# A change to a kernel

A Trainium2 kernel in raw Bass. Each change is traced through the code before it is run; then its result is given, and at the end why.

## The inputs

From the reference program:

~~~python
kernel_name = 'mk_cond_resid_d4_seqx_r4_1d0675'
~~~

The reference program's inputs, by name, type and shape:

~~~text
x: float32 [32, 256, 256]
cond_512: float32 [32, 128]
L0_cond_down_project: float32 [256, 64]
L0_cond_down_gamma: float32 [128, 64]
L0_cond_down_beta: float32 [128, 64]
L0_cond_up_project: float32 [64, 256]
L0_cond_up_gamma: float32 [128, 256]
L0_cond_up_beta: float32 [128, 256]
L1_cond_weight: float32 [256, 256]
L1_cond_bias: float32 [256]
L1_cond_affine_w: float32 [256, 128]
L1_cond_affine_b: float32 [256]
L2_cond_k_aff_w: float32 [256, 128]
L2_cond_k_aff_b: float32 [256]
L2_cond_k_w: float32 [256, 256]
L2_cond_k_b: float32 [256]
L2_cond_o_aff_w: float32 [256, 128]
L2_cond_o_aff_b: float32 [256]
L2_cond_o_w: float32 [256, 256]
L2_cond_o_b: float32 [256]
L3_cond_W_dec: float32 [128, 7710]
L3_cond_b_dec: float32 [7710]
L3_cond_V: float32 [30, 256]
~~~

## The kernel

This version passes the check below. Parts that the changes do not touch are left out, as marked.

~~~python
from contextlib import ExitStack
import numpy as np
import concourse.bass as bass
from concourse import mybir
F32 = mybir.dt.float32
ALU = mybir.AluOpType
ACT = mybir.ActivationFunctionType
AX = mybir.AxisListType
P = 128
C = 2
H, DH = 16, 16
G = 8
NG = 32
NQ = 4
NC = 4
CLAMP = 256.0
EPS = 1e-8
SETUP = 11392
UNROLL = 6
PA_STYLE1, PA_STYLEK, PA_DEMOD1, PA_N = 0, 2, 4, 6
PB_STYLEO, PB_DEMODO, PB_ULAST, PB_U = 0, 2, 4, 5
def build(nc, xT, condT, from_cond, w3T, columns, dproj, uproj, kb, wdec, bdec, bdec_last, vmat, ident, outT):
    B, _, _, S = xT.shape
    D = C * P
    HID = uproj.shape[0]
    K = vmat.shape[0]
    CD = condT.shape[0]
    GAIN = float(np.float32(1.0) / np.sqrt(CD).astype(np.float32))
    SCALE = 1.0 / float(np.sqrt(DH))
    KP = HID // 2 + 2
    PB_N = PB_U + C * KP
    NROW = 2 * HID + 2 * D + D
    R_DG, R_DB, R_UG, R_UB, R_DK = 0, HID, 2 * HID, 2 * HID + D, 2 * HID + 2 * D
    W = C * S
    assert W == 512 and S == 2 * P and D == H * DH
    with ExitStack() as ctx:
        def sb(name, shape, dt=F32):
            return ctx.enter_context(nc.sbuf_tensor(name, shape, dt))
        def psum(name):
            return ctx.enter_context(nc.psum_tensor(name, [P, W], F32))
        def sem(name):
            return ctx.enter_context(nc.semaphore(name))
        rows_dram = nc.dram_tensor("rows_dram", [B, NROW], F32).ap()
        cond = sb("cond", [CD, B])
# ... lines 45 to 52 left out
        idn = sb("idn", [P, P])
        pa_all, pb_all = sb("pa_all", [P, B, PA_N]), sb("pb_all", [P, B, PB_N])
# ... lines 55 to 58 left out
        xin = sb("xin", [P, 2, W])
# ... lines 60 to 64 left out
        am = sb("am", [P, 2 * W])
        pair = sb("pair", [P, 2])
# ... lines 67 to 69 left out
        su = sb("su", [P, SETUP])
        sc, ex, pr, on, ot, zz, xo0 = (su[:, (D + 1) * K + W * n:(D + 1) * K + W * (n + 1)] for n in range(7))
# ... lines 72 to 74 left out
        at = (D + 1) * K
        wds = su[:, 0:at]
        fcs = su[0:CD, at:at + 5 * D + 2 * HID]
        afs = [fcs[:, n * D:(n + 1) * D] for n in range(3)]
        at += 5 * D + 2 * HID
        rows = su[0:B, at:at + NROW]
        at += NROW
        rk0, rk1 = su[0:B, at:at + D], su[0:B, at + D:at + 2 * D]
        at += 2 * D
        def setup_columns(at, n):
            return su[:, at:at + n * C * B].rearrange("p (n c b) -> p n c b", n=n, c=C)
        sty, sty2 = setup_columns(at, 3), setup_columns(at + 3 * C * B, 3)
        at += 6 * C * B
        dem, dt1, dt2 = (setup_columns(at + 2 * C * B * n, 2) for n in range(3))
        assert at + 6 * C * B <= SETUP
        gbd, gbu = fcs[:, 3 * D:3 * D + 2 * HID], fcs[:, 3 * D + 2 * HID:]
        ps_h, ps_f, ps_1, ps_k = (psum(n) for n in ("ps_h", "ps_f", "ps_1", "ps_k"))
        ps_o = ps_k
        ps_g = ctx.enter_context(nc.psum_tensor("ps_g", [P, 4, W], F32))
        ps_s, ps_a, ps_t, ps_l = (ps_g[:, n, :] for n in range(4))
        ps_p = ps_t
        LOW, LOWP = slice(HID, HID + K), slice(HID, HID + KP)
        ld_cond, ld_w3, ld_small = sem("ld_cond"), sem("ld_w3"), sem("ld_small")
        ld_gamma, ld_wdec = sem("ld_gamma"), [sem("ld_wdec0"), sem("ld_wdec1")]
        bc0_ready, bc1_ready = sem("bc0_ready"), sem("bc1_ready")
        rows_out = sem("rows_out")
        x_in = [sem("x_in0"), sem("x_in1")]
        bc_in = [sem("bc_in0"), sem("bc_in1")]
        out_st = [sem("out_st0"), sem("out_st1")]
        bk_in, bv_in, vx_in = ([sem(n + "0"), sem(n + "1")] for n in ("bk_in", "bv_in", "vx_in"))
        zero_m, zero_k, zero_v = sem("zero_m"), sem("zero_k"), sem("zero_v")
        su_pe, su_act, su_dve = sem("su_pe"), sem("su_act"), sem("su_dve")
        dec_done, dec_turned, dec_out = sem("dec_done"), sem("dec_turned"), sem("dec_out")
        pa_ready, pb_ready, w1_ready, wo_ready = sem("pa_ready"), sem("pb_ready"), sem("w1_ready"), sem("wo_ready")
        wd_half, wu_half, wk_half = sem("wd_half"), sem("wu_half"), sem("wk_half")
        wd_ready, wu_ready, wk_ready = sem("wd_ready"), sem("wu_ready"), sem("wk_ready")
        down_done, up_done, l1_done, key_done = sem("down_done"), sem("up_done"), sem("l1_done"), sem("key_done")
        hid_ready, x1_ready, y1_ready, yc_ready, x2_ready = (
            sem("hid_ready"), sem("x1_ready"), sem("y1_ready"), sem("yc_ready"), sem("x2_ready"))
        kx_ready, ct_ready, km_ready, vt_ready = sem("kx_ready"), sem("ct_ready"), sem("km_ready"), sem("vt_ready")
        s_done, max_ready, sd_ready, ex_ready = sem("s_done"), sem("max_ready"), sem("sd_ready"), sem("ex_ready")
        sum_ready, inv_ready, pr_ready = sem("sum_ready"), sem("inv_ready"), sem("pr_ready")
        p_done, am_ready = sem("p_done"), sem("am_ready")
        av_done, on_ready, t_done, ot_ready = sem("av_done"), sem("on_ready"), sem("t_done"), sem("ot_ready")
        o_done, z_ready, x3_ready = sem("o_done"), sem("z_ready"), sem("x3_ready")
        r_done, rr_ready, l3_done, xo_ready = sem("r_done"), sem("rr_ready"), sem("l3_done"), sem("xo_ready")
        def after(eng, s, b, per=1):
            if isinstance(b, int) and b < 0:
                return
            eng.wait_ge(s, (b + 1) * per if per > 1 else b + 1)
        def pair_count(b, par):
            return (b - par) * 8 + 16
        def quarters_count(b, slot):
            return (b - slot) * (8 * NQ) + 16 * NQ
        N_SMALL = 7
        SU_STY, SU_STY2, SU_VARK, SU_ROWS, SU_VAR1, SU_DEMOD1, SU_VARO, SU_DEMODO, SU_PAIR, SU_LAST = 1, 2, 3, 7, 8, 13, 14, 19, 20, 21
        SA_SQK, SA_SQ, SA_ROOTK, SA_ROWS, SA_STY, SA_PA0, SA_ROOT1, SA_ROOTO = 1, 2, 3, 4, 5, 6, 7, 8
        SP_STY, SP_BC0, SP_VARK, SP_ROWS, SP_VAR1, SP_BC1, SP_DK, SP_VARO, SP_LAST = 1, 2, 3, 4, 5, 6, 7, 8, 9
        FIRST, LAST = 8, 26
        assert (LAST - FIRST) % UNROLL == 0 and LAST + 5 < B
        def has(b):
            return not isinstance(b, int) or 0 <= b < B
        def steps(eng, step):
            for i in range(-4, FIRST):
                step(i, i % UNROLL)
            with eng.Fori(FIRST, LAST - UNROLL + 1, UNROLL) as i:
                for j in range(UNROLL):
                    step(i + j, (FIRST + j) % UNROLL)
            for i in range(LAST, B + 2):
                step(i, i % UNROLL)
        block = ctx.enter_context(nc.Block())
        @block.sync
        def _(sp):
            sp.dma_start(cond[:, :], condT).then_inc(ld_cond, 16)
            sp.dma_start(fcs[:, 0:3 * D], from_cond[:, 0:3 * D]).then_inc(ld_cond, 16)
            sp.dma_start(cols[:, :, :], columns).then_inc(ld_cond, 16)
            sp.dma_start(w3s[:, :, :, :], w3T).then_inc(ld_w3, 16)
            small = [(dpj[:, :, :], dproj), (upj[:, :], uproj), (kbr[:, :], kb.to_broadcast([P, D])),
                     (bds[:, :, :], bdec), (bdl[LOW, :], bdec_last), (vms[LOW, :], vmat), (idn[:, :], ident)]
            assert len(small) == N_SMALL
            sp.wait_ge(zero_m, 1)
            for dst, src in small:
                sp.dma_start(dst, src).then_inc(ld_small, 16)
            sp.dma_start(xin[:, 0, :], xT[0].rearrange("p c s -> p (c s)")).then_inc(x_in[0], 16)
            sp.dma_start(xin[:, 1, :], xT[1].rearrange("p c s -> p (c s)")).then_inc(x_in[1], 16)
            sp.wait_ge(su_act, SA_ROWS)
            sp.dma_start(rows_dram[:, 0:R_DK], rows[:, 0:R_DK]).then_inc(rows_out, 16)
            sp.wait_ge(su_dve, SU_ROWS)
            sp.dma_start(rows_dram[:, R_DK:], rows[:, R_DK:]).then_inc(rows_out, 16)
            sp.wait_ge(rows_out, 32)
            for b in (2, 3):
                after(sp, wd_ready, b - 2)
                after(sp, wu_ready, b - 2)
                sp.dma_start(bc[:, b - 2, :], rows_dram[b:b + 1, :].to_broadcast([P, NROW])).then_inc(bc_in[b - 2], 16)
            def keys_to_diagonal(b, slot):
                after(sp, ct_ready, b)
                after(sp, s_done, b - 2)
                for q in range(NQ):
                    sp.dma_start(bk[32 * q:32 * q + 32, slot, q, :], ct[32 * q:32 * q + 32, :]).then_inc(bk_in[slot], 16)
            def values_to_rows(b, slot):
                after(sp, vt_ready, b)
                if b >= 2:
                    sp.wait_ge(bv_in[slot], quarters_count(b - 2, slot))
                for a in range(2):
                    for n in range(2):
                        sp.dma_start(vx[n:P:2, slot, a * D:(a + 1) * D], vt[a:P:2, slot, n * D:(n + 1) * D]).then_inc(vx_in[slot], 16)
            def values_to_diagonal(b, slot):
                sp.wait_ge(vx_in[slot], quarters_count(b, slot))
                after(sp, av_done, b - 2)
                for q in range(NQ):
                    sp.dma_start(bv[32 * q:32 * q + 32, slot, q, :], vx[32 * q:32 * q + 32, slot, :]).then_inc(bv_in[slot], 16)
            sp.wait_ge(zero_k, 1)
            sp.wait_ge(zero_v, 1)
            keys_to_diagonal(0, 0)
            values_to_rows(0, 0)
# ... lines 190 to 195 left out
        def _(pe):
# ... lines 197 to 204 left out
            pe.matmul(ps_f[:, 0:2 * HID], first, gbd, start=True, stop=True)
            pe.matmul(ps_1[:, :], first, gbu, start=True, stop=True).then_inc(su_pe, 1)
            pe.wait_ge(su_act, SA_SQK)
            pe.wait_ge(su_dve, SU_STY2)
            for c in range(C):
                mm = pe.matmul(ps_g[0:B, 0, 0:D], sty2[:, 1, c, :], x3[:, 0, c * D:(c + 1) * D],
                               start=(c == 0), stop=(c == C - 1))
            mm.then_inc(su_pe, 1)
            pe.matmul(ps_g[0:B, 1, 0:2 * HID], cond[:, :], gbd, start=True, stop=True)
            pe.matmul(ps_g[0:B, 2, :], cond[:, :], gbu, start=True, stop=True).then_inc(su_pe, 1)
            pe.wait_ge(su_act, SA_SQ)
            pe.wait_ge(ld_small, 16 * N_SMALL)
            def second_scales():
                pe.wait_ge(su_act, SA_ROWS)
                pe.matmul(ps_g[:, 2, 0:2 * HID], second, gbd, start=True, stop=True)
                pe.matmul(ps_l, second, gbu, start=True, stop=True).then_inc(su_pe, 1)
            def first_key_demodulations():
                pe.wait_ge(su_dve, SU_ROWS)
                for b in range(2):
                    mm = pe.matmul(ps_g[:, 0, b * D:(b + 1) * D], idn[0:B, b:b + 1].to_broadcast([B, P]), rows[:, R_DK:R_DK + D],
                                   start=True, stop=True)
                mm.then_inc(su_pe, 1)
            def variances(out, n, sq):
                for o in range(C):
                    for c in range(C):
                        mm = pe.matmul(out[:, o * B:(o + 1) * B], sq[:, c * D + o * P:c * D + (o + 1) * P], sty2[:, n, c, :],
                                       start=(c == 0), stop=(c == C - 1), skip_group_check=True)
                mm.then_inc(su_pe, 1)
            def decoder(part):
                pe.wait_ge(ld_wdec[part // 2], 16)
                c, k0 = part // 2, (part % 2) * (K // 2)
                after(pe, dec_turned, part - 2)
                of_feature = wds[:, c * P * K:(c + 1) * P * K].rearrange("p (q f k) -> p q k f", q=4, k=K)
                for q in range(4):
                    mm = pe.matmul(ps_g[32 * q:32 * q + 32, 1 + part % 2 * 2, 0:K // 2 * 32], cond[:, :],
                                   of_feature[:, q, k0:k0 + K // 2, :], start=True, stop=True, skip_group_check=True)
                mm.then_inc(dec_done, 1)
            def decoder_last():
                pe.matmul(ps_h[LOW, 0:B], wds[:, D * K:(D + 1) * K], cond[:, :], start=True, stop=True,
                          skip_group_check=True).then_inc(su_pe, 1)
            def last_row(b):
                return min(b, B - 1) if isinstance(b, int) else b
            def down_and_l3_in(b, par, b3, slot):
                if has(b):
                    after(pe, wd_ready, b)
                    pe.wait_ge(x_in[par], pair_count(b, par))
                    after(pe, hid_ready, b - 1)
                if has(b3):
# ... lines 253 to 255 left out
                for c in range(C):
# ... lines 257 to 261 left out
                    if has(b3):
                        mm = pe.matmul(ps_h[LOWP, 0:S], pb[:, slot, PB_U + c * KP:PB_U + (c + 1) * KP], x3[:, slot, c * S:(c + 1) * S],
                                       start=(c == 0), stop=(c == C - 1), skip_group_check=True)
                        if c == C - 1:
                            mm.then_inc(r_done, 1)
            def up_and_l3_out(b, b3):
                if has(b):
                    after(pe, wu_ready, b)
                    after(pe, hid_ready, b)
                    after(pe, x1_ready, b - 1)
                if has(b3):
                    after(pe, rr_ready, b3)
                    after(pe, xo_ready, b3 - 1)
                for c in range(C):
                    if has(b):
                        mm = pe.matmul(ps_f[:, c * S:(c + 1) * S], wu[:, c * P:(c + 1) * P], hid[:, :],
                                       start=True, stop=True, skip_group_check=True)
                        if c == C - 1:
                            mm.then_inc(up_done, 1)
                    if has(b3):
                        mm = pe.matmul(ps_l[:, c * S:(c + 1) * S], vms[LOWP, c * P:(c + 1) * P], rr[LOWP, :],
                                       start=True, stop=True, skip_group_check=True)
                        if c == C - 1:
                            mm.then_inc(l3_done, 1)
            def l1(b):
                after(pe, w1_ready, b)
                after(pe, x1_ready, b)
                after(pe, y1_ready, b - 1)
                for o in range(C):
                    for c in range(C):
                        mm = pe.matmul(ps_1[:, o * S:(o + 1) * S], w1[:, c, o * P:(o + 1) * P],
                                       x1[:, c * S:(c + 1) * S], start=(c == 0), stop=(c == C - 1),
                                       skip_group_check=True)
                mm.then_inc(l1_done, 1)
            def key(b, slot, par):
                after(pe, wk_ready, b)
                after(pe, x2_ready, b)
                after(pe, kx_ready, b - 1)
                after(pe, z_ready, b - 4)
                for a in range(2):
                    for c in range(C):
                        mm = pe.matmul(ps_k[:, a * D:(a + 1) * D], x2[:, slot, c * S + a * P:c * S + (a + 1) * P],
                                       wk[:, par, c, :], start=(c == 0), stop=(c == C - 1), skip_group_check=True)
                mm.then_inc(key_done, 1)
            def scores(b, slot):
                after(pe, km_ready, b)
                pe.wait_ge(bk_in[slot], quarters_count(b, slot))
                after(pe, sd_ready, b - 1)
                out = ps_s.rearrange("p (m q r j) -> p m r q j", q=NQ, r=2, j=H)
                for m in range(NC):
                    for r in range(2):
                        for c in range(NC):
                            g = r * 16 + c * NC + m
                            mm = pe.matmul(out[32 * c:32 * c + 32, m, r], km[:, 2 * H * g:2 * H * (g + 1)],
                                           bk[:, slot, :, H * g:H * g + H], start=True, stop=True, skip_group_check=True)
                mm.then_inc(s_done, 1)
            def turn_probs(b):
                after(pe, pr_ready, b)
                after(pe, ot_ready, b - 1)
                for n in range(W // P):
                    mm = pe.transpose(ps_p[:, n * P:(n + 1) * P], pr[:, n * P:(n + 1) * P], idn[:, :])
                mm.then_inc(p_done, 1)
            def attend(b, slot):
                pe.wait_ge(bv_in[slot], quarters_count(b, slot))
                after(pe, am_ready, b)
                after(pe, on_ready, b - 1)
                for m in range(NC):
                    for a in range(2):
                        for c in range(NC):
                            g = m * 8 + c * 2 + a
                            v = a * 16 + c * NC + m
                            at = (m * 2 + a) * NQ * DH
                            mm = pe.matmul(ps_a[32 * c:32 * c + 32, at:at + NQ * DH], am[:, 2 * H * g:2 * H * (g + 1)],
                                           bv[:, slot, :, DH * v:DH * v + DH], start=True, stop=True, skip_group_check=True)
                mm.then_inc(av_done, 1)
            def turn(b):
                after(pe, on_ready, b)
                after(pe, am_ready, b)
                for c in range(C):
                    tokens = ps_t[:, c * S:(c + 1) * S].rearrange("p (t r m) -> p r m t", t=G, r=2)
                    for r in range(2):
                        mm = pe.transpose(tokens[:, r], on[:, r * D + c * P:r * D + (c + 1) * P], idn[:, :])
                mm.then_inc(t_done, 1)
            def out_proj(b, par):
                after(pe, wo_ready, b)
                after(pe, ot_ready, b)
                after(pe, z_ready, b - 1)
                after(pe, kx_ready, last_row(b + 3))
                for o in range(C):
                    for c in range(C):
                        mm = pe.matmul(ps_o[:, o * S:(o + 1) * S], wo[:, par, c, o * P:(o + 1) * P],
                                       ot[:, c * S:(c + 1) * S], start=(c == 0), stop=(c == C - 1),
                                       skip_group_check=True)
                mm.then_inc(o_done, 1)
            def fill(i, j):
                down_and_l3_in(i + 4, j % 2, i - 2, j % 2)
                if i == -4:
                    variances(ps_k, 0, x2[:, 0, :])
                up_and_l3_out(i + 4, i - 2)
                if has(i + 1):
                    scores(i + 1, (j + 1) % 2)
                if has(i + 3):
                    key(i + 3, (j + 3) % UNROLL, (j + 1) % 2)
                if i == -4:
                    second_scales()
                l1(i + 4)
                if i == -4:
                    first_key_demodulations()
                    pe.wait_ge(bc1_ready, 2)
                    variances(ps_l, 2, x2[:, 1, :])
                if has(i + 1):
                    decoder(0)
                    decoder(1)
                    decoder_last()
                    turn_probs(i + 1)
            def step(i, j):
                if i == B:
                    out_proj(i - 1, (j + 1) % 2)
                if i == 2:
                    pe.wait_ge(su_dve, SU_LAST)
                if has(i + 4) or has(i - 2):
                    down_and_l3_in(i + 4, j % 2, i - 2, j % 2)
                if has(i + 1):
                    scores(i + 1, (j + 1) % 2)
                if i == 0:
                    decoder(2)
                    decoder(3)
                    pe.wait_ge(dec_turned, 3)
                if has(i - 1) and i < B:
                    out_proj(i - 1, (j + 1) % 2)
                if has(i):
                    attend(i, j % 2)
                if has(i + 4) or has(i - 2):
                    up_and_l3_out(i + 4, i - 2)
                if has(i + 3):
                    key(i + 3, (j + 3) % UNROLL, (j + 1) % 2)
                if has(i):
                    turn(i)
                if has(i + 4):
                    l1(i + 4)
                if has(i + 1):
                    turn_probs(i + 1)
            for i in range(-4, 0):
                fill(i, i % UNROLL)
            for i in range(0, B + 2):
                step(i, i % UNROLL)
        @block.scalar
        def _(act):
# ... lines 410 to 413 left out
            act.activation(x2[:, 1, :], wos[:, :, :].rearrange("p c d -> p (c d)"), ACT.Square).then_inc(su_act, 1)
            act.dma_start(wds[:, 0:P * K], wdec[:, 0:P * K]).then_inc(ld_wdec[0], 16)
            act.wait_ge(su_pe, SP_BC0)
            act.copy(bc[:, 0, 0:2 * HID], ps_f[:, 0:2 * HID])
            act.copy(bc[:, 0, R_UG:R_UG + 2 * D], ps_1[:, :]).then_inc(bc0_ready, 1)
            act.wait_ge(su_dve, SU_VARK)
            act.activation(rk1[:, :], rk0[:, :], ACT.Sqrt).then_inc(su_act, 1)
            act.wait_ge(su_pe, SP_ROWS)
            act.copy(rows[:, 0:2 * HID], ps_g[0:B, 1, 0:2 * HID])
            act.copy(rows[:, R_UG:R_UG + 2 * D], ps_g[0:B, 2, :]).then_inc(su_act, 1)
            def put_styles():
                act.wait_ge(su_dve, SU_STY)
                act.copy(pa_all[:, :, PA_STYLE1:PA_STYLE1 + 2].rearrange("p b c -> p c b"), sty[:, 0, :, :])
                act.copy(pa_all[:, :, PA_STYLEK:PA_STYLEK + 2].rearrange("p b c -> p c b"), sty[:, 1, :, :])
                act.copy(pb_all[:, :, PB_STYLEO:PB_STYLEO + 2].rearrange("p b c -> p c b"), sty[:, 2, :, :]).then_inc(su_act, 1)
                act.wait_ge(su_act, SA_STY)
                act.copy(pa[:, 0:PA_DEMOD1], pa_all[:, 0, 0:PA_DEMOD1]).then_inc(su_act, 1)
            def put_demodulation():
                act.wait_ge(su_dve, SU_DEMOD1)
                act.copy(pa[:, PA_DEMOD1:], pa_all[:, 0, PA_DEMOD1:]).then_inc(pa_ready, 1)
            def root(n, su):
                act.wait_ge(su_dve, su)
                act.activation(dt1[:, n, :, :], dem[:, n, :, :], ACT.Sqrt).then_inc(su_act, 1)
            def load_x(b, par):
                after(act, x1_ready, b - 2)
                act.dma_start(xin[:, par, :], xT[bass.ds(b, 1), :, :, :].rearrange("o p c s -> p (o c s)")).then_inc(x_in[par], 16)
            def load_bc(b, par):
                after(act, wk_ready, b - 2)
# ... lines 442 to 444 left out
            def store(b, par):
                after(act, xo_ready, b)
                act.dma_start(outT[bass.ds(b, 1), :, :, :].rearrange("o p c s -> p (o c s)"), xo[par]).then_inc(out_st[par], 16)
            def pair_keys(b):
                if isinstance(b, int) and b == 0:
                    act.wait_ge(su_dve, SU_PAIR)
                after(act, ct_ready, b)
                after(act, s_done, b - 1)
                for x in range(2):
                    ins = act.activation(km[:, :].rearrange("p (u x h) -> p x u h", x=2, h=H)[:, x], ct[:, :].rearrange("p (u h) -> p u h", h=H), ACT.Copy, scale=pair[:, x:x + 1])
                ins.then_inc(km_ready, 1)
            def put_parameters(b):
                after(act, wk_ready, b - 1)
                after(act, y1_ready, b - 1)
                if isinstance(b, int) and b == 0:
                    act.wait_ge(su_act, SA_PA0)
                else:
                    act.copy(pa[:, :], pa_all[:, bass.ds(b, 1), :].rearrange("p o n -> p (o n)")).then_inc(pa_ready, 1)
            def make_w1(b):
                if not isinstance(b, int) or b > 0:
                    after(act, pa_ready, b)
                after(act, l1_done, b - 1)
                for c in range(C):
                    ins = act.activation(w1[:, c, :], w1s[:, c, :], ACT.Copy, scale=pa[:, PA_STYLE1 + c:PA_STYLE1 + c + 1])
                ins.then_inc(w1_ready, 1)
            def make_wo(b, par):
                if isinstance(b, int) and b == 0:
                    act.wait_ge(dec_out, 1)
                    act.wait_ge(su_dve, SU_DEMODO)
                after(act, r_done, b - 2)
                after(act, rr_ready, b - 2)
                act.copy(pb[:, par, :], pb_all[:, bass.ds(b, 1), :].rearrange("p o n -> p (o n)")).then_inc(pb_ready, 1)
                after(act, pb_ready, b)
                after(act, o_done, b - 2)
                for c in range(C):
                    ins = act.activation(wo[:, par, c, :], wos[:, c, :], ACT.Copy, scale=pb[:, par, PB_STYLEO + c:PB_STYLEO + c + 1])
                ins.then_inc(wo_ready, 1)
            def relu(b):
                after(act, down_done, b)
                after(act, up_done, b - 1)
                act.activation(hid[:, :], ps_h[0:HID, 0:S], ACT.Relu).then_inc(hid_ready, 1)
            def y(b):
                after(act, l1_done, b)
                after(act, pa_ready, b)
                after(act, yc_ready, b - 1)
                for c in range(C):
                    ins = act.activation(y1[:, c * S:(c + 1) * S], ps_1[:, c * S:(c + 1) * S], ACT.Identity,
                                         scale=pa[:, PA_DEMOD1 + c:PA_DEMOD1 + c + 1], bias=b1s[:, c:c + 1])
                ins.then_inc(y1_ready, 1)
            def take_probs(b):
                after(act, p_done, b)
                after(act, av_done, b - 1)
                for x in range(2):
                    ins = act.activation(am[:, :].rearrange("p (u x h) -> p x u h", x=2, h=H)[:, x], ps_p.rearrange("p (u h) -> p u h", h=H), ACT.Copy, scale=pair[:, x:x + 1])
                ins.then_inc(am_ready, 1)
            def exp(b):
                after(act, sd_ready, b)
                after(act, pr_ready, b - 1)
                after(act, sum_ready, b - 1)
                act.activation(ex, sc, ACT.Exp, scale=SCALE).then_inc(ex_ready, 1)
            def take_turned(b):
                after(act, t_done, b)
                after(act, o_done, b - 1)
                act.copy(ot, ps_t).then_inc(ot_ready, 1)
            def z(b, par):
                after(act, o_done, b)
                after(act, x3_ready, b - 1)
                for c in range(C):
                    ins = act.activation(zz[:, c * S:(c + 1) * S], ps_o[:, c * S:(c + 1) * S], ACT.Identity,
                                         scale=pb[:, par, PB_DEMODO + c:PB_DEMODO + c + 1], bias=obs[:, c:c + 1])
                ins.then_inc(z_ready, 1)
            def r(b, par):
                after(act, r_done, b)
                after(act, l3_done, b - 1)
                act.activation(rr[LOWP, :], ps_h[LOWP, 0:S], ACT.Identity, bias=pb[LOWP, par, PB_ULAST:PB_ULAST + 1]).then_inc(rr_ready, 1)
            def loads(b, par):
                if has(b) and (not isinstance(b, int) or b >= 2):
                    load_x(b, par)
                    if isinstance(b, int) and b == 4:
                        act.wait_ge(rows_out, 32)
                    if not isinstance(b, int) or b >= 4:
                        load_bc(b, par)
            def fill(i, j):
                relu(i + 4)
                if i == -4:
                    put_styles()
                put_parameters(i + 4)
                make_w1(i + 4)
                if i == -4:
                    root(0, SU_VAR1)
                    act.wait_ge(su_pe, SP_BC1)
                    act.copy(bc[:, 1, 0:2 * HID], ps_g[:, 2, 0:2 * HID]).then_inc(bc1_ready, 1)
                    act.copy(bc[:, 1, R_UG:R_UG + 2 * D], ps_l).then_inc(bc1_ready, 1)
                    put_demodulation()
                if has(i + 1):
                    exp(i + 1)
                    pair_keys(i + 2)
                y(i + 4)
                if i == -3:
                    pair_keys(0)
                if i == -4:
                    act.dma_start(wds[:, P * K:], wdec[:, P * K:]).then_inc(ld_wdec[1], 16)
                    root(1, SU_VARO)
                loads(i + 6, j % 2)
            def step(i, j):
                if isinstance(i, int) and i < 0:
                    fill(i, j)
                    return
                if isinstance(i, int) and i == B:
                    z(i - 1, (j + 1) % 2)
                if has(i + 4):
                    put_parameters(i + 4)
                if has(i):
                    take_probs(i)
                if has(i + 4):
                    relu(i + 4)
                if has(i - 2):
                    r(i - 2, j % 2)
                if has(i + 1):
                    exp(i + 1)
                if isinstance(i, int) and i == 1:
                    make_wo(0, 0)
                if has(i - 1) and not (isinstance(i, int) and i == B):
                    z(i - 1, (j + 1) % 2)
                if has(i + 4):
                    make_w1(i + 4)
                if has(i + 2):
                    pair_keys(i + 2)
                if has(i) and not (isinstance(i, int) and i == 0):
                    make_wo(i, j % 2)
                if has(i):
                    take_turned(i)
                if has(i - 2):
                    store(i - 2, j % 2)
                loads(i + 6, j % 2)
                if has(i + 4):
                    y(i + 4)
# ... lines 582 to 585 left out
        def _(pool):
            pool.memset(vms[:, :], 0.0).then_inc(zero_m, 1)
            pool.memset(pb_all[:, :, PB_ULAST:PB_N], 0.0).then_inc(zero_m, 1)
            pool.memset(bk[:, :, :, :], 0.0).then_inc(zero_k, 1)
            def make_x2(b, slot):
# ... lines 591 to 607 left out
            def make_wk(b, par):
                after(pool, pa_ready, b)
                after(pool, wk_ready, b - 1)
                after(pool, key_done, b - 2)
                pool.wait_ge(bc_in[par], pair_count(b - 2, par))
                pool.tensor_tensor(wk[:, par, :, :], wks[:, :, :], bc[:, par, R_DK:R_DK + D].unsqueeze(1).to_broadcast([P, C, D]),
                                   ALU.mult).then_inc(wk_half, 1)
                after(pool, wk_half, b - 4)
                pool.tensor_tensor(wk[:, par, :, :], wk[:, par, :, :], pa[:, PA_STYLEK:PA_STYLEK + C].unsqueeze(2).to_broadcast([P, C, D]),
                                   ALU.mult).then_inc(wk_ready, 1)
# ... lines 618 to 638 left out
            def fill(i, j):
                scale_down(i + 5, (j + 1) % 2)
                scale_up(i + 5, (j + 1) % 2)
                if has(i + 1):
                    probs(i + 1)
                make_x2(i + 4, (j + 4) % UNROLL)
            def step(i, j):
                if isinstance(i, int) and i < 0:
                    fill(i, j)
                    return
                if has(i + 4):
                    make_wk(i + 4, j % 2)
                if has(i + 3) and not (isinstance(i, int) and i == 0):
                    make_x2(i + 3, (j + 3) % UNROLL)
                if has(i + 5):
                    scale_down(i + 5, (j + 1) % 2)
                if has(i - 1):
                    make_x3(i - 1, (j - 1) % UNROLL, (j + 1) % 2)
                if has(i + 1):
                    probs(i + 1)
                if has(i + 5):
                    scale_up(i + 5, (j + 1) % 2)
# ... lines 661 to 667 left out
        def _(dve):
            count = [0]
            def setup(ins):
                count[0] += 1
                ins.then_inc(su_dve, 1)
                dve.wait_ge(su_dve, count[0])
            dve.wait_ge(su_pe, SP_STY)
# ... lines 675 to 684 left out
            assert count[0] == SU_STY2
            def newton(var, root, tmp, out):
                yield dve.reciprocal(tmp, root)
                yield dve.tensor_tensor(root, tmp, tmp, ALU.mult)
# ... lines 689 to 697 left out
            def variances(n, ps, made):
                dve.wait_ge(su_pe, made)
                setup(dve.tensor_scalar(dem[:, n, :, :].rearrange("p c b -> p (c b)"), ps[:, 0:C * B], EPS, None, ALU.add))
            def demodulation(n, root, dst):
                dve.wait_ge(su_act, root)
                var, first, tmp = (t[:, n, :, :].rearrange("p c b -> p (c b)") for t in (dem, dt1, dt2))
                for ins in newton(var, first, tmp, var):
                    setup(ins)
                setup(dve.tensor_copy(dst.rearrange("p b c -> p c b"), dem[:, n, :, :]))
            def first_demodulation():
                variances(0, ps_k, SP_VAR1)
                assert count[0] == SU_VAR1
                demodulation(0, SA_ROOT1, pa_all[:, :, PA_DEMOD1:PA_DEMOD1 + 2])
                assert count[0] == SU_DEMOD1
            def output_demodulation():
                variances(1, ps_l, SP_VARO)
                assert count[0] == SU_VARO
                demodulation(1, SA_ROOTO, pb_all[:, :, PB_DEMODO:PB_DEMODO + 2])
                assert count[0] == SU_DEMODO
            def rows_of_pairs():
                dve.wait_ge(ld_small, 16 * N_SMALL)
                setup(dve.tensor_reduce(pair[:, :], idn[:, :].rearrange("p (m x) -> p x m", x=2), AX.X, ALU.max))
                assert count[0] == SU_PAIR
            def decoder_last():
                dve.wait_ge(zero_m, 2)
                dve.wait_ge(ld_small, 16 * N_SMALL)
                dve.wait_ge(su_pe, SP_LAST)
                setup(dve.tensor_scalar(pb_all[LOW, :, PB_ULAST], ps_h[LOW, 0:B], bdl[LOW, 0:1], None, ALU.add))
                assert count[0] == SU_LAST
            def turn_decoder(part):
                dve.wait_ge(zero_m, 2)
                dve.wait_ge(dec_done, part + 1)
                at = PB_U + part // 2 * KP + part % 2 * (K // 2)
                dve.transpose(pb_all[:, :, at:at + K // 2].rearrange("p b k -> p k b"),
                              ps_g[:, 1 + part % 2 * 2, 0:K // 2 * 32]).then_inc(dec_turned, 1)
            def decoder_bias():
                dve.wait_ge(dec_turned, 4)
                dst = pb_all[:, :, PB_U:PB_N].rearrange("p b (c k) -> p b c k", c=C)[:, :, :, 0:K]
                dve.tensor_tensor(dst, dst, bds[:, :, :].unsqueeze(1).to_broadcast([P, B, C, K]), ALU.add).then_inc(dec_out, 1)
            def make_wk(b, par):
                after(dve, pa_ready, b)
                after(dve, key_done, b - 2)
                if b < 2:
                    dve.wait_ge(su_pe, SP_DK)
                    demod = ps_g[:, 0, b * D:(b + 1) * D]
                else:
                    dve.wait_ge(bc_in[par], pair_count(b - 2, par))
                    demod = bc[:, par, R_DK:R_DK + D]
                for c in range(C):
                    ins = dve.scalar_tensor_tensor(out=wk[:, par, c, :], in0=wks[:, c, :], scalar=pa[:, PA_STYLEK + c:PA_STYLEK + c + 1],
                                                   in1=demod, op0=ALU.mult, op1=ALU.mult)
                ins.then_inc(wk_ready, 1)
            def make_x1(b, par):
                after(dve, up_done, b)
                after(dve, l1_done, b - 1)
                after(dve, x2_ready, b - 1)
                dve.scalar_tensor_tensor(out=x1[:, :], in0=xin[:, par, :], scalar=2.0, in1=ps_f[:, :],
                                         op0=ALU.mult, op1=ALU.add).then_inc(x1_ready, 1)
            def clip(b):
                after(dve, y1_ready, b)
                after(dve, x2_ready, b - 1)
                dve.tensor_scalar(yc[:, :], y1[:, :], -CLAMP, CLAMP, ALU.max, ALU.min).then_inc(yc_ready, 1)
            def take_keys(b):
                after(dve, key_done, b)
                after(dve, ct_ready, b - 1)
                after(dve, vt_ready, b - 1)
                dve.tensor_tensor(kx[:, :].rearrange("p (a f) -> p a f", a=2), ps_k[:, :].rearrange("p (a f) -> p a f", a=2),
                                  kbr[:, :].unsqueeze(1).to_broadcast([P, 2, D]), ALU.add).then_inc(kx_ready, 1)
            def turn_keys(b, slot):
                after(dve, kx_ready, b)
                after(dve, km_ready, b - 1)
                if not isinstance(b, int) or b >= 1:
                    dve.wait_ge(bk_in[1 - slot], quarters_count(b - 1, 1 - slot))
                dve.transpose(ct[:, :].rearrange("p (u h) -> p h u", h=H),
                              kx[:, :].rearrange("p (a h d) -> p h d a", a=2, h=H)).then_inc(ct_ready, 1)
            def turn_values(b, slot):
                after(dve, kx_ready, b)
                if not isinstance(b, int) or b >= 2:
                    dve.wait_ge(vx_in[slot], quarters_count(b - 2, slot))
                dve.transpose(vt[:, slot, :].rearrange("p (u d) -> p d u", d=DH),
                              kx[:, :].rearrange("p (a j d) -> p d j a", a=2, j=H)).then_inc(vt_ready, 1)
            def softmax_max(b):
                after(dve, s_done, b)
                dve.tensor_reduce(smax[:, :], ps_s.rearrange("p (u j) -> p u j", j=H), AX.X, ALU.max).then_inc(max_ready, 1)
            def softmax_shift(b):
                after(dve, max_ready, b)
                after(dve, ex_ready, b - 1)
                dve.tensor_tensor(sc.rearrange("p (u j) -> p u j", j=H), ps_s.rearrange("p (u j) -> p u j", j=H),
                                  smax[:, :].unsqueeze(2).to_broadcast([P, NG, H]), ALU.subtract).then_inc(sd_ready, 1)
            def softmax_sum(b):
                after(dve, ex_ready, b)
                dve.tensor_reduce(ssum[:, :], ex.rearrange("p (u j) -> p u j", j=H), AX.X, ALU.add).then_inc(sum_ready, 1)
            def softmax_inverse(b):
                after(dve, sum_ready, b)
                after(dve, pr_ready, b - 1)
                dve.reciprocal(sinv[:, :], ssum[:, :]).then_inc(inv_ready, 1)
            def turn_attended(b):
                after(dve, av_done, b)
                after(dve, t_done, b - 1)
                dve.transpose(on.rearrange("p (r h d) -> p d r h", r=2, h=H),
                              ps_a.rearrange("p (m d) -> p d m", d=DH)).then_inc(on_ready, 1)
            def make_out(b, par):
                after(dve, l3_done, b)
                after(dve, x3_ready, b)
                if not isinstance(b, int) or b >= 2:
                    dve.wait_ge(out_st[par], (b - par) * 8)
                dve.tensor_tensor(xo[par], x3[:, par, :], ps_l, ALU.add).then_inc(xo_ready, 1)
            def fill(i, j):
                make_x1(i + 4, j % 2)
                if i == -4:
                    first_demodulation()
                make_wk(i + 4, j % 2)
                if i == -2 or i == -3:
                    take_keys(i + 3)
                    turn_keys(i + 3, (j + 1) % 2)
                    turn_values(i + 3, (j + 1) % 2)
                if has(i + 1):
                    softmax_max(i + 1)
                    softmax_shift(i + 1)
                    take_keys(i + 3)
                    turn_keys(i + 3, (j + 1) % 2)
                    softmax_sum(i + 1)
                    softmax_inverse(i + 1)
                clip(i + 4)
                if i == -4:
                    output_demodulation()
                    rows_of_pairs()
                if has(i + 1):
                    turn_values(i + 3, (j + 1) % 2)
                    turn_decoder(0)
                    turn_decoder(1)
                    decoder_last()
            def step(i, j):
                if isinstance(i, int) and i < 0:
                    fill(i, j)
                    return
                if has(i + 3) and not (isinstance(i, int) and i == 0):
                    clip(i + 3)
                if has(i + 1):
                    softmax_max(i + 1)
                    softmax_shift(i + 1)
                if isinstance(i, int) and i == 0:
                    turn_decoder(2)
                if has(i + 1):
                    softmax_sum(i + 1)
                    softmax_inverse(i + 1)
                if has(i):
                    turn_attended(i)
                if has(i + 4):
                    make_x1(i + 4, j % 2)
                if has(i - 2):
                    make_out(i - 2, j % 2)
                if has(i + 3):
                    take_keys(i + 3)
                    turn_keys(i + 3, (j + 1) % 2)
                    turn_values(i + 3, (j + 1) % 2)
                if isinstance(i, int) and i == 0:
                    turn_decoder(3)
                    decoder_bias()
            steps(dve, step)
def kernel(x, cond_512, L0_cond_down_project, L0_cond_down_gamma, L0_cond_down_beta, L0_cond_up_project,
           L0_cond_up_gamma, L0_cond_up_beta, L1_cond_weight, L1_cond_bias, L1_cond_affine_w, L1_cond_affine_b,
           L2_cond_k_aff_w, L2_cond_k_aff_b, L2_cond_k_w, L2_cond_k_b, L2_cond_o_aff_w, L2_cond_o_aff_b,
           L2_cond_o_w, L2_cond_o_b, L3_cond_W_dec, L3_cond_b_dec, L3_cond_V):
    import numpy as _np
    import concourse.bacc as _bacc
    from concourse import mybir as _mybir
    from concourse.bass_utils import run_bass_kernel_spmd as _run
    B, S, D = x.shape
    K = L3_cond_V.shape[0]
    def chunks(w):
        w = _np.asarray(w)
        return w.reshape(D // 128, 128, -1).transpose(1, 0, 2)
    def column(v):
        return _np.asarray(v).reshape(D // 128, 128).T
    arrays = {
        "xT": _np.asarray(x).transpose(0, 2, 1).reshape(B, D // 128, 128, S).transpose(0, 2, 1, 3),
        "condT": _np.asarray(cond_512).T,
        "from_cond": _np.concatenate([_np.asarray(L1_cond_affine_w).T, _np.asarray(L2_cond_k_aff_w).T,
                                      _np.asarray(L2_cond_o_aff_w).T, _np.asarray(L0_cond_down_gamma),
                                      _np.asarray(L0_cond_down_beta), _np.asarray(L0_cond_up_gamma),
                                      _np.asarray(L0_cond_up_beta)], 1),
        "w3T": _np.stack([chunks(_np.asarray(w).T) for w in (L1_cond_weight, L2_cond_k_w, L2_cond_o_w)], 1),
        "columns": _np.stack([column(v) for v in (L1_cond_affine_b, L2_cond_k_aff_b, L2_cond_o_aff_b,
                                                  L1_cond_bias, L2_cond_o_b)], 1),
        "dproj": chunks(L0_cond_down_project),
        "uproj": _np.asarray(L0_cond_up_project),
        "kb": _np.asarray(L2_cond_k_b).reshape(1, D),
        "wdec": _np.asarray(L3_cond_W_dec),
        "bdec": chunks(_np.asarray(L3_cond_b_dec)[:D * K].reshape(D, K)),
        "bdec_last": _np.asarray(L3_cond_b_dec)[D * K:].reshape(K, 1),
        "vmat": _np.asarray(L3_cond_V),
        "ident": _np.eye(128, dtype=_np.float32),
    }
    arrays = {n: _np.ascontiguousarray(a) for n, a in arrays.items()}
    nc = _bacc.Bacc("TRN2", target_bir_lowering=False, num_devices=1)
    args = [nc.dram_tensor(n, a.shape, _mybir.dt.from_np(a.dtype), kind="ExternalInput").ap() for n, a in arrays.items()]
    args.append(nc.dram_tensor("outT", arrays["xT"].shape, _mybir.dt.float32, kind="ExternalOutput").ap())
    build(nc, *args)
    r = _run(nc, [arrays], core_ids=[0])
    out = _np.asarray(r.results[0]["outT"])
    return out.transpose(0, 2, 1, 3).reshape(B, D, S).transpose(0, 2, 1)
~~~

## The check

Each version is built for the chip and then run in the instruction-level simulator with its race detector on. The run must end, and the outputs must be finite and agree with the reference within bounds. A version can fail by a data race, a semaphore race, a deadlock, NaN or inf, wrong values, a read of memory that it has not written, or a refusal by the build. The simulator fills memory that was never written with NaN and refuses most reads of bytes that still belong to an earlier tile.

## Change 1, to the kernel above

~~~diff
--- before.py
+++ after.py
@@ -92,7 +92,8 @@
         ps_o = ps_k
         ps_g = ctx.enter_context(nc.psum_tensor("ps_g", [P, 4, W], F32))
         ps_s, ps_a, ps_t, ps_l = (ps_g[:, n, :] for n in range(4))
-        ps_p = ps_t
+        def turned_probs(b):
+            return ps_1[:, :] if isinstance(b, int) and b >= B - 3 else ps_t
         LOW, LOWP = slice(HID, HID + K), slice(HID, HID + KP)
         ld_cond, ld_w3, ld_small = sem("ld_cond"), sem("ld_w3"), sem("ld_small")
         ld_gamma, ld_wdec = sem("ld_gamma"), [sem("ld_wdec0"), sem("ld_wdec1")]
@@ -127,7 +128,7 @@
         def quarters_count(b, slot):
             return (b - slot) * (8 * NQ) + 16 * NQ
         N_SMALL = 7
-        SU_STY, SU_STY2, SU_VARK, SU_ROWS, SU_VAR1, SU_DEMOD1, SU_VARO, SU_DEMODO, SU_PAIR, SU_LAST = 1, 2, 3, 7, 8, 13, 14, 19, 20, 21
+        SU_STY, SU_STY2, SU_VARK, SU_ROWS, SU_VAR1, SU_DEMOD1, SU_PAIR, SU_VARO, SU_DEMODO, SU_LAST = 1, 2, 3, 7, 8, 13, 14, 15, 20, 21
         SA_SQK, SA_SQ, SA_ROOTK, SA_ROWS, SA_STY, SA_PA0, SA_ROOT1, SA_ROOTO = 1, 2, 3, 4, 5, 6, 7, 8
         SP_STY, SP_BC0, SP_VARK, SP_ROWS, SP_VAR1, SP_BC1, SP_DK, SP_VARO, SP_LAST = 1, 2, 3, 4, 5, 6, 7, 8, 9
         FIRST, LAST = 8, 26
@@ -163,6 +164,8 @@
             sp.dma_start(rows_dram[:, R_DK:], rows[:, R_DK:]).then_inc(rows_out, 16)
             sp.wait_ge(rows_out, 32)
             for b in (2, 3):
+                after(sp, x1_ready, b - 2)
+                sp.dma_start(xin[:, b - 2, :], xT[b].rearrange("p c s -> p (c s)")).then_inc(x_in[b - 2], 16)
                 after(sp, wd_ready, b - 2)
                 after(sp, wu_ready, b - 2)
                 sp.dma_start(bc[:, b - 2, :], rows_dram[b:b + 1, :].to_broadcast([P, NROW])).then_inc(bc_in[b - 2], 16)
@@ -230,14 +233,14 @@
                         mm = pe.matmul(out[:, o * B:(o + 1) * B], sq[:, c * D + o * P:c * D + (o + 1) * P], sty2[:, n, c, :],
                                        start=(c == 0), stop=(c == C - 1), skip_group_check=True)
                 mm.then_inc(su_pe, 1)
-            def decoder(part):
-                pe.wait_ge(ld_wdec[part // 2], 16)
-                c, k0 = part // 2, (part % 2) * (K // 2)
-                after(pe, dec_turned, part - 2)
-                of_feature = wds[:, c * P * K:(c + 1) * P * K].rearrange("p (q f k) -> p q k f", q=4, k=K)
-                for q in range(4):
-                    mm = pe.matmul(ps_g[32 * q:32 * q + 32, 1 + part % 2 * 2, 0:K // 2 * 32], cond[:, :],
-                                   of_feature[:, q, k0:k0 + K // 2, :], start=True, stop=True, skip_group_check=True)
+            def decoder(c):
+                pe.wait_ge(ld_wdec[c], 16)
+                after(pe, dec_turned, c - 1)
+                of_half = wds[:, c * P * K:(c + 1) * P * K].rearrange("p (q h n) -> p q h n", q=4, h=2)
+                for h in range(2):
+                    for q in range(4):
+                        mm = pe.matmul(ps_g[32 * q:32 * q + 32, 1 + 2 * h, 0:16 * K], cond[:, :],
+                                       of_half[:, q, h, :], start=True, stop=True, skip_group_check=True)
                 mm.then_inc(dec_done, 1)
             def decoder_last():
                 pe.matmul(ps_h[LOW, 0:B], wds[:, D * K:(D + 1) * K], cond[:, :], start=True, stop=True,
@@ -317,9 +320,12 @@
                 mm.then_inc(s_done, 1)
             def turn_probs(b):
                 after(pe, pr_ready, b)
-                after(pe, ot_ready, b - 1)
+                if isinstance(b, int) and b >= B - 3:
+                    after(pe, y1_ready, B - 1)
+                else:
+                    after(pe, ot_ready, b - 1)
                 for n in range(W // P):
-                    mm = pe.transpose(ps_p[:, n * P:(n + 1) * P], pr[:, n * P:(n + 1) * P], idn[:, :])
+                    mm = pe.transpose(turned_probs(b)[:, n * P:(n + 1) * P], pr[:, n * P:(n + 1) * P], idn[:, :])
                 mm.then_inc(p_done, 1)
             def attend(b, slot):
                 pe.wait_ge(bv_in[slot], quarters_count(b, slot))
@@ -371,7 +377,6 @@
                     variances(ps_l, 2, x2[:, 1, :])
                 if has(i + 1):
                     decoder(0)
-                    decoder(1)
                     decoder_last()
                     turn_probs(i + 1)
             def step(i, j):
@@ -384,12 +389,20 @@
                 if has(i + 1):
                     scores(i + 1, (j + 1) % 2)
                 if i == 0:
-                    decoder(2)
-                    decoder(3)
-                    pe.wait_ge(dec_turned, 3)
+                    decoder(1)
+                    up_and_l3_out(i + 4, i - 2)
+                    key(i + 3, (j + 3) % UNROLL, (j + 1) % 2)
+                    pe.wait_ge(dec_turned, 2)
+                    attend(i, j % 2)
+                    l1(i + 4)
+                    turn(i)
+                    turn_probs(i + 1)
+                    return
+                if i == B - 1:
+                    attend(i, j % 2)
                 if has(i - 1) and i < B:
                     out_proj(i - 1, (j + 1) % 2)
-                if has(i):
+                if has(i) and i < B - 1:
                     attend(i, j % 2)
                 if has(i + 4) or has(i - 2):
                     up_and_l3_out(i + 4, i - 2)
@@ -495,7 +508,7 @@
                 after(act, p_done, b)
                 after(act, av_done, b - 1)
                 for x in range(2):
-                    ins = act.activation(am[:, :].rearrange("p (u x h) -> p x u h", x=2, h=H)[:, x], ps_p.rearrange("p (u h) -> p u h", h=H), ACT.Copy, scale=pair[:, x:x + 1])
+                    ins = act.activation(am[:, :].rearrange("p (u x h) -> p x u h", x=2, h=H)[:, x], turned_probs(b).rearrange("p (u h) -> p u h", h=H), ACT.Copy, scale=pair[:, x:x + 1])
                 ins.then_inc(am_ready, 1)
             def exp(b):
                 after(act, sd_ready, b)
@@ -530,6 +543,8 @@
                     put_styles()
                 put_parameters(i + 4)
                 make_w1(i + 4)
+                if i == -2:
+                    root(1, SU_VARO)
                 if i == -4:
                     root(0, SU_VAR1)
                     act.wait_ge(su_pe, SP_BC1)
@@ -542,10 +557,10 @@
                 y(i + 4)
                 if i == -3:
                     pair_keys(0)
-                if i == -4:
+                if i == -3:
                     act.dma_start(wds[:, P * K:], wdec[:, P * K:]).then_inc(ld_wdec[1], 16)
-                    root(1, SU_VARO)
-                loads(i + 6, j % 2)
+                if i >= -2:
+                    loads(i + 6, j % 2)
             def step(i, j):
                 if isinstance(i, int) and i < 0:
                     fill(i, j)
@@ -724,14 +739,14 @@
                 dve.wait_ge(su_pe, SP_LAST)
                 setup(dve.tensor_scalar(pb_all[LOW, :, PB_ULAST], ps_h[LOW, 0:B], bdl[LOW, 0:1], None, ALU.add))
                 assert count[0] == SU_LAST
-            def turn_decoder(part):
+            def turn_decoder(c):
                 dve.wait_ge(zero_m, 2)
-                dve.wait_ge(dec_done, part + 1)
-                at = PB_U + part // 2 * KP + part % 2 * (K // 2)
-                dve.transpose(pb_all[:, :, at:at + K // 2].rearrange("p b k -> p k b"),
-                              ps_g[:, 1 + part % 2 * 2, 0:K // 2 * 32]).then_inc(dec_turned, 1)
+                dve.wait_ge(dec_done, c + 1)
+                at = PB_U + c * KP
+                dve.transpose(pb_all[:, :, at:at + K].rearrange("p b k -> p k b"),
+                              ps_g[:, 1:4:2, 0:16 * K].rearrange("p h (f k) -> p k h f", k=K)).then_inc(dec_turned, 1)
             def decoder_bias():
-                dve.wait_ge(dec_turned, 4)
+                dve.wait_ge(dec_turned, 2)
                 dst = pb_all[:, :, PB_U:PB_N].rearrange("p b (c k) -> p b c k", c=C)[:, :, :, 0:K]
                 dve.tensor_tensor(dst, dst, bds[:, :, :].unsqueeze(1).to_broadcast([P, B, C, K]), ALU.add).then_inc(dec_out, 1)
             def make_wk(b, par):
@@ -807,6 +822,8 @@
                 if i == -4:
                     first_demodulation()
                 make_wk(i + 4, j % 2)
+                if i == -2:
+                    output_demodulation()
                 if i == -2 or i == -3:
                     take_keys(i + 3)
                     turn_keys(i + 3, (j + 1) % 2)
@@ -820,13 +837,11 @@
                     softmax_inverse(i + 1)
                 clip(i + 4)
                 if i == -4:
-                    output_demodulation()
                     rows_of_pairs()
                 if has(i + 1):
                     turn_values(i + 3, (j + 1) % 2)
+                    decoder_last()
                     turn_decoder(0)
-                    turn_decoder(1)
-                    decoder_last()
             def step(i, j):
                 if isinstance(i, int) and i < 0:
                     fill(i, j)
@@ -837,13 +852,15 @@
                     softmax_max(i + 1)
                     softmax_shift(i + 1)
                 if isinstance(i, int) and i == 0:
-                    turn_decoder(2)
+                    turn_decoder(1)
+                    decoder_bias()
+                    make_x1(i + 4, j % 2)
                 if has(i + 1):
                     softmax_sum(i + 1)
                     softmax_inverse(i + 1)
                 if has(i):
                     turn_attended(i)
-                if has(i + 4):
+                if has(i + 4) and not (isinstance(i, int) and i == 0):
                     make_x1(i + 4, j % 2)
                 if has(i - 2):
                     make_out(i - 2, j % 2)
@@ -851,9 +868,6 @@
                     take_keys(i + 3)
                     turn_keys(i + 3, (j + 1) % 2)
                     turn_values(i + 3, (j + 1) % 2)
-                if isinstance(i, int) and i == 0:
-                    turn_decoder(3)
-                    decoder_bias()
             steps(dve, step)
 def kernel(x, cond_512, L0_cond_down_project, L0_cond_down_gamma, L0_cond_down_beta, L0_cond_up_project,
            L0_cond_up_gamma, L0_cond_up_beta, L1_cond_weight, L1_cond_bias, L1_cond_affine_w, L1_cond_affine_b,
~~~

### Trace

1. The hunks in order.
- `ps_p` becomes `turned_probs(b)`: `ps_1` for int b >= B-3, else `ps_t` (ps_g bank 2).
- The `SU_*` constants are renumbered: PAIR 14, VARO 15, DEMODO 20, LAST 21.
- SP now loads xin for b = 2, 3 on `x_in`, each behind `x1_ready` b-2.
- `decoder(c)` fills banks 1 and 3 of `ps_g` with one chunk. `dec_done` and `dec_turned` now count to 2.
- `turn_probs` waits `y1_ready` B-1 for the last three.
- PE fill drops `decoder(1)`. PE step 0 is reordered with an early return. Step B-1 attends first.
- ACT `take_probs` reads `turned_probs(b)`.
- ACT `root(1)` moves to i=-2, the `wds[:, P*K:]` DMA moves to i=-3, and `loads` starts at i=-2.
- DVE `turn_decoder(c)` reads both banks. `decoder_bias` waits for 2.
- `output_demodulation` moves to i=-2, `decoder_last` goes before `turn_decoder(0)`, and step 0 is reordered.

2. Counts on su_dve. At i=-4: DEMOD1 is 13, then `rows_of_pairs` makes 14. At i=-2: VARO 15, then five more make 20. At i=-1: `decoder_last` makes 21. All asserts hold. ACT `pair_keys(0)` waits 14 at i=-3, and the DVE gives it at i=-4. `root(1)` waits 15 and raises su_act to 8 = SA_ROOTO, in the same order as before.

3. Does the late `output_demodulation` block? On DVE at i=-2 it follows `make_x1(2)` and `make_wk(2)`. These need pa_ready 2, which ACT gives before `root(1)`, and bc_in[0] 16 from SP. No cycle. It reads `ps_l`, and the next writer of bank 3 is `decoder(0)` at PE i=-1. Before it stands `key(2)` with `after(pe, kx_ready, b - 1)`, kx_ready for b=1. DVE issues that after the demodulation, whose `setup` waits for each instruction. Ordered. The dem/dt1/dt2 bytes lie in `su`. The `sc`, `ex` and `pr` writes come at i=-1. `x2[:,1,:]` is read by PE `variances` at i=-4. `make_x2` is partly left out, but `y1_ready` for b=1 itself follows `l1_done` for b=1, which comes after that matmul on PE.

4. Decoder layout. The wds columns of a chunk are (q, f, k) with 32 f per q, and `h=2` splits f into 16 + 16. A matmul writes 16*K columns, the same as K//2*32 for even K, inside one bank. The transpose input `p k h f` gives 32 values of f per k, and the output `p k b` gives 32 values of b per k, so partition 32q+f receives feature f. The free pattern has three dims, as `kx` has in `turn_keys`. The Trainium skill's advanced page states that one instruction may read several PSUM banks. Values agree. The destination K columns from PB_U + c*KP match `decoder_bias`.

5. Does `turn_decoder` collide with bank 2, where `turn_probs(0)` writes? Slice 1:4:2 names banks 1 and 3 only, so the banks are disjoint. `decoder(1)` waits dec_turned 1, and `attend(0)` follows `pe.wait_ge(dec_turned, 2)`. Closed.

6. Step 0 for deadlock. PE runs decoder(1), up(4), key(3), attend(0), l1(4), turn(0), turn_probs(1). DVE runs softmax shift, turn_decoder(1), bias, make_x1(4) on up_done 4. PE up(4) needs hid_ready 4. ACT gives it after take_probs(0), fed by PE i=-1. `turn_attended(0)` needs av_done 0, whose predecessors key(3) and am_ready 0 are fed from i=-1 and take_probs. l1(4) needs w1_ready 4, which ACT issues before `take_turned(0)`. No cycle.

7. Last steps, B=32 on the numbers FIRST/LAST. turn_probs(29) at i=28 waits for all 32 y1_ready, and the last `l1` was at i=27. turn_probs(30) rewrites ps_1 after attend(29), which waited am_ready 29. The same holds for 31. Does turn(29) overwrite an unread ps_t now that the ot_ready wait is gone? `out_proj(28)` waits ot_ready 28 before it. At i=31, attend(31) then out_proj(30) with ot_ready 30 still precede turn(31). am_ready 31 needs only p_done 31 and av_done 30. ACT uses ints from 26 on, so both sides choose the same bank.

8. xin loads. SP b=2 waits x1_ready 0 and brings x_in[0] to 32 = pair_count(2,0). ACT b=4 waits x1_ready 2, itself behind the PE wait for 32. SP reaches x1_ready 1 without needing its own later bc load for b=3. Closed.

9. The moved wds DMA. `act.dma_start(wds[:, P*K:], ...)` writes columns P*K to (D+1)*K with `ld_wdec[1]`. Readers: decoder(1) waits `ld_wdec[1]`. But `decoder_last()` reads `wds[:, D*K:(D+1)*K]` at PE i=-1 with no wait of its own, and decoder(0) waits only `ld_wdec[0]`. What ordered it before? The DMA was issued by ACT at i=-4, ahead of `load_x(2)` and `load_x(3)` on the same ACT queue, and PE waited x_in for 2 at i=-2 and for 3 at i=-1. An in-order view of one queue would therefore cover the read. The DMA page of the Trainium skill does not grant that order as a guarantee, so that cover was already weak.

10. Does any cover remain? The DMA is now issued at the end of ACT i=-3. Later ACT DMAs are load_x(4), load_bc(4) at i=-2 and b=5 at i=-1. PE at i=-1 waits x_in for b=3, now from SP. wd_ready and wu_ready for 3 rest on SP's bc_in[1]. x_in for 4 and wd_ready 4 are waited at i=0, after `decoder_last`. kx_ready 1, x2_ready 2, km_ready 0 and y1_ready 2 carry nothing about a completed ACT DMA. The first wait on `ld_wdec[1]` is decoder(1) at i=0. So the DMA write and the PE read of the last K columns have no ordering on the printed lines, even under the in-order-queue view. The left-out parts of `down_and_l3_in` are not judged.

11. Weighing. Everything else closes on a printed wait, the left-out parts not judged. The unordered pair is the `wds[:, P*K:]` write against the `decoder_last` matmul. The two-iteration gap probably lets the data land, so NaN is less likely than a report of a data race. Passing remains possible if the detector does not track this pair, since the old version also lacked a direct wait. The forecast is a data race.

Verdict before the run: it fails with a data race (chance of passing: 32 in 100).

### Result

The version failed with a data race.

~~~text
RaceCondition: Single-core race (core 0)
READ(su) without proper synchronization with prior op WRITE(su) that updates ld_wdec1 to 16, but this READ only waited on ld_wdec1 >= 0. The prior op is SDMA packets on HWDGE queue of Activation (qActDynamicHW) engines 0,1,2,3,4,5,6,7,8,9,10,11,12,13,14,15 (#2 on engine 0).
Prior Instruction I-4721 : ACT DMACopy out=[dt.float32@su_set+3840:[[11392, 128], [1, 3870]]] in=[dt.float32@wdec_set+3840:[[7710, 128], [1, 3870]]] queue=qActDynamicHW mode=Copy oob_is_err=True cce_op=AluOpType.bypass single_packet=False ant_dge_precooked=True  update:S[ld_wdec1]+=16
Current Instruction I-816 :  PE Matmult out=[dt.float32@ps_h_set+32768:[[512, 30], [1, 32]]] in=[dt.float32@cond_set:[[32, 128], [1, 32]], dt.float32@su_set+7680:[[11392, 128], [1, 30]]] start_tensor_calc=True stop_tensor_calc=True tile_size=(128, 32) tile_position=(0, 64)  update:S[su_pe]++1
~~~

## Trying a fix

Step 10 found this fault. The prior write, `su` columns 3840 to 7709, is the moved `wds[:, P*K:]` DMA; the current read starts at 7680 = D*K, which is `decoder_last`. It waits on `ld_wdec1 >= 0`, so the repair supplies `ld_wdec[1]` at 16 before that matmul.

~~~diff
--- before.py
+++ after.py
@@ -244,4 +244,5 @@
                 mm.then_inc(dec_done, 1)
             def decoder_last():
+                pe.wait_ge(ld_wdec[1], 16)
                 pe.matmul(ps_h[LOW, 0:B], wds[:, D * K:(D + 1) * K], cond[:, :], start=True, stop=True,
                           skip_group_check=True).then_inc(su_pe, 1)
~~~

The full count of 16 means that all of the DMA has landed before `decoder_last` reads. ACT issues the DMA at the end of i=-3, needing nothing that PE gives at i=-1 or later, so the wait closes no cycle and changes no count. The remaining risk is a second fault hidden behind the first: the two-bank transpose, the reordered step 0 or the final `ps_1` use. The printed waits for these appear to close, which favours passing. Chance of passing: 85 in 100.

The patched version passed the check.

The pass confirms that waiting for the full count before `decoder_last` cures the fault and closes no cycle; no hunk of the change was tested alone, and the patched version was not run on a chip. The whole change stays. `decoder_last` has to wait for the second `wdec` load, since it reads its bytes; `turn_probs(0)`, which does not read them, now waits behind it in PE order. Another place to mend is the load: a separate, earlier DMA for the last K columns, with its own wait (not run).

## Why change 1 failed

The rule is on the Trainium skill's DMA page: data has landed once the full completion count has arrived.

Before the change the DMA left ACT at i=-4, ahead of `load_x(2)` and `load_x(3)`, and PE waited their `x_in` counts before the read. That was its cover.

A chip is exposed too. A late DMA would give wrong `ps_h` values (not run).

The trace in hindsight. The forecast of the trace was right. Steps 9 and 10 decided it.

Step 9 is false in "does not grant that order as a guarantee". The DMA page says that each engine's increment lands only after every earlier write from that engine. Both transfers span 128 partitions, so k = 16, and the full `x_in` count covered the old read.

Step 3 clears the dem/dt1/dt2 bytes with "The `sc`, `ex` and `pr` writes". With HID 64 the dem/dt1/dt2 bytes start at 10910 and end at 11294, inside `xo0` (10782 to 11294), which DVE `make_out(0)` likely writes at i=2; the definition of `xo` is left out.

Steps 3 and 10 touch left-out parts of `make_x2` and `scale_down`. The result settles step 11's doubt whether the detector tracks this pair. The patched version's pass bears out that everything else closes, as far as this check sees.

To carry over. When a DMA is issued later, or loads behind it move to another queue, list every reader of its bytes, tail columns included. For each, find the wait for the full count of its semaphore, or for that of a later same-queue DMA over at least the same engines, that precedes the read.
